# Layer norm, three SAGE graph layers and a GINE layer with residual

A Trainium2 kernel in raw Bass, and a series of changes to it. Each change is traced through the code, then its result is given.

The kernel normalises node rows, runs three SAGE layers through a dense path or an edge-tile path chosen by `spill`, then one GINE layer over edge tiles. In `edge_pass` GpSimd gathers table rows (except in the `count` kind) for each tile of 125 edges into a ring of 10 slots, taking indices from `slot_idx`, and PE aggregates messages with a one-hot matmul into PSUM. In the `gine` kind PE also transposes and mixes edge attributes, VectorE adds the gathered rows into `pre`, and ScalarE applies Gelu into `msg`. Counting semaphores order the engines: `slot_ready` releases gathers, `gathered` releases their readers, `pre_ready` and `msg_ready` pass tiles on, and `agg_done` returns slots. Several semaphores are raised at the start of a pass by the number of free slots, so one formula serves every tile.

## The inputs

The reference program's inputs, by name, type and shape:

~~~text
x: float32 [3125, 128]
src: int32 [53125]
dst: int32 [53125]
edge_attr_128: float32 [53125, 128]
L0_gnn_W1l: float32 [128, 128]
L0_gnn_b1: float32 [128]
L0_gnn_W1r: float32 [128, 128]
L0_gnn_W2l: float32 [128, 128]
L0_gnn_b2: float32 [128]
L0_gnn_W2r: float32 [128, 128]
L0_gnn_W3l: float32 [128, 128]
L0_gnn_b3: float32 [128]
L0_gnn_W3r: float32 [128, 128]
L1_gnn_We1: float32 [128, 128]
L1_gnn_be1: float32 [128]
L1_gnn_We2: float32 [128, 128]
L1_gnn_be2: float32 [128]
L1_gnn_Wu1: float32 [128, 128]
L1_gnn_bu1: float32 [128]
L1_gnn_Wu2: float32 [128, 128]
L1_gnn_bu2: float32 [128]
L1_gnn_eps: float32 [1]
~~~

## The kernel

This version passes the check below. Parts that the changes do not touch are left out, as marked.

~~~python
from contextlib import ExitStack
import numpy as np
import concourse.bass as bass
from concourse import mybir
ALU = mybir.AluOpType
ACT = mybir.ActivationFunctionType
AX = mybir.AxisListType
F32 = mybir.dt.float32
BF16 = mybir.dt.bfloat16
I32 = mybir.dt.int32
F16 = mybir.dt.float16
P = 128
D = 128
BANK = 512
EPS_LN = 1e-5
class Shapes:
    def __init__(self, n_nodes, n_edges):
        self.N, self.E = n_nodes, n_edges
        self.NP = 125
        self.NB = n_nodes // self.NP
        self.EP = 125
        self.TG = 5
# ... lines 23 to 31 left out
RING = 10
SB_RING = 5
PS_RING = 2
def semaphores(nc, ctx, prefix=""):
    taken = []
    def sem(name):
        taken.append(nc.alloc_semaphore(prefix + name))
        return taken[-1]
# ... lines 40 to 46 left out
def gnn_kernel(nc, t, out):
    s = Shapes(t["x"].shape[0], t["src"].shape[0])
    table = nc.dram_tensor("table", (s.N, D), F32, kind="Internal").ap()
    counts = nc.dram_tensor("counts", (s.NB, s.N), F16, kind="Internal").ap()
    lists = {n: nc.dram_tensor("list_" + n, (P, s.NT + RING), dt, kind="Internal").ap()
             for n, dt in (("src_idx", I32), ("dst_abs", F32), ("dst_rel", F32))}
    engines = (nc.sync, nc.gpsimd, nc.scalar, nc.vector, nc.tensor)
    with ExitStack() as ctx:
        k = {}
        def tensors(ctx, **shapes):
            for name, (shape, dt) in shapes.items():
                again = "_2" if name in k else ""
                k[name] = ctx.enter_context(nc.sbuf_tensor(name + again, shape, dt))
        k["ps"] = ctx.enter_context(nc.psum_tensor("ps", [P, 8 * BANK], F32))
# ... lines 61 to 64 left out
        with ExitStack() as first:
            tensors(first, x=([P, s.NB * D], F32), iota=([P, BANK], F32), iota16=([P, BANK], F16),
                    zeros=([P, BANK], BF16), src_idx=([P, s.NT + RING], I32), dst_abs=([P, s.NT], F32),
                    dst_rel=([P, s.NT], F32))
            prepare(nc, s, t, k)
            save_lists(nc, s, k, lists)
            layer_norm(nc, s, k, "ln0")
        with ExitStack() as dense:
# ... lines 73 to 88 left out
            with nc.Else():
# ... lines 90 to 92 left out
                dense_layers(nc, s, k)
        tensors(ctx, src_idx=([P, s.NT + RING], I32), dst_abs=([P, s.NT], F32), dst_rel=([P, s.NT], F32),
                iota=([P, BANK], F32), zeros=([P, BANK], BF16), cnt1=([1, s.N], F32), hT=([P, s.N], F32),
                aT=([P, s.N + s.W], F32), rcntT=([P, s.N], F32), x=([P, s.NB * D], F32),
# ... lines 97 to 99 left out
        load_second(nc, s, t, k, lists)
        def edges(kind, name):
            for first in range(0, s.CH, 4):
                n = min(4, s.CH - first)
                zero_sums(nc, s, k, n)
                edge_pass(nc, s, t, k, table, kind, (first, n), f"{name}g{first}")
                take_sums(nc, s, k, first, n)
        with nc.If(spill):
            for e in engines:
                e.nop()
            edges("count", "cnt")
            take_counts(nc, s, k)
            turn_rows(nc, s, k, table, None, "turn0")
            for layer in (1, 2, 3):
                edges("sage", f"sage{layer}")
                sage_nodes(nc, s, k, table, layer)
        with nc.Else():
# ... lines 117 to 126 left out
        with nc.Else():
            for e in engines:
                e.nop()
            edge_pass(nc, s, t, k, table, "gine", None, "ginew")
        gine_nodes(nc, s, k, out)
def prepare(nc, s, t, k):
    with ExitStack() as ctx:
        def sb(name, shape, dt=F32):
            return ctx.enter_context(nc.sbuf_tensor(name, shape, dt))
# ... lines 136 to 147 left out
        G, T = s.NG, s.TG
        block = ctx.enter_context(nc.Block())
        @block.sync
        def _(sp):
            for n in ("src", "dst"):
                sp.dma_start(ed[n][0:G, :], t[n].rearrange("(g e) -> g e", g=G)).then_inc(edges_in, 16)
            sp.dma_start(k["x"][0:s.NP, :].rearrange("p (b d) -> p b d", d=D),
                         t["x"].rearrange("(b p) d -> p b d", p=s.NP)).then_inc(x_in, 16)
            for n in raw:
                sp.dma_start(raw[n][:, :], t["L0_gnn_" + n]).then_inc(loaded, 16)
            for n in ("b1", "b2", "b3"):
                sp.dma_start(k[n][:, :], t["L0_gnn_" + n].rearrange("(a d) -> a d", a=1)).then_inc(small, 16)
            sp.dma_start(epst[:, :], t["L1_gnn_eps"].rearrange("(a d) -> a d", a=1)).then_inc(small, 16)
            sp.wait_ge(small, 16 * 4)
            sp.wait_ge(x_in, 16)
        @block.gpsimd
        def _(pool):
            nc.gpsimd.iota(iota_i[:, :], pattern=[[1, BANK]], base=0, channel_multiplier=0).then_inc(made, 1)
            nc.gpsimd.memset(k["ident"][:, :], 0.0).then_inc(chain, 1)
            pool.wait_ge(chain, 1)
            nc.gpsimd.affine_select(out=k["ident"][:, :], in_=k["ident"][:, :], compare_op=ALU.not_equal,
                                    fill=1.0, base=0, pattern=[[-1, P]], channel_multiplier=1).then_inc(made, 1)
            nc.gpsimd.memset(k["ones"][:, :], 1.0).then_inc(made, 1)
            nc.gpsimd.memset(k["zeros"][:, :], 0.0).then_inc(made, 1)
        @block.vector
        def _(dve):
            n = [0]
            def step(ins):
                n[0] += 1
                ins.then_inc(ev, 1)
                dve.wait_ge(ev, n[0])
            step(dve.memset(k["src_idx"][:, :], 0))
            dve.wait_ge(edges_in, 32)
            step(dve.tensor_copy(srcf[0:G, :], ed["src"][0:G, :]))
            step(dve.tensor_copy(dstf[0:G, :], ed["dst"][0:G, :]))
            step(dve.tensor_reduce(col[0:G, 0:1], dstf[0:G, :], AX.X, ALU.min))
            step(dve.tensor_reduce(col[0:G, 1:2], dstf[0:G, :], AX.X, ALU.max))
            step(dve.tensor_scalar(relf[0:G, :], dstf[0:G, :], col[0:G, 0:1], None, ALU.subtract))
            step(dve.tensor_scalar(col[0:G, 3:4], col[0:G, 1:2], col[0:G, 0:1], float(s.W), ALU.subtract, ALU.is_ge))
            dve.wait_ge(turned, 1)
            for i, (dst, m) in enumerate((("src_idx", 0), ("dst_abs", 1), ("dst_rel", 2))):
                step(dve.tensor_copy(k[dst][0:s.EP, 0:s.NT].rearrange("p (g j) -> p j g", j=T),
                                     k["ps"][0:s.EP, m * BANK:m * BANK + T * G].rearrange("p (j g) -> p j g", j=T)))
            step(dve.tensor_copy(k["starts"][0:1, :], k["ps"][0:1, 3 * BANK:3 * BANK + G]))
            step(dve.tensor_reduce(viol[0:1, :], k["ps"][0:1, 3 * BANK + G:3 * BANK + 2 * G], AX.X, ALU.max))
            step(dve.tensor_copy(k["spill"][0:1, :], viol[0:1, :]))
            dve.wait_ge(made, 1)
# ... lines 195 to 197 left out
            for i, w in enumerate(raw):
                step(dve.tensor_copy(k[w][:, :], k["ps"][:, 4 * BANK + i * D:4 * BANK + (i + 1) * D]))
            step(dve.tensor_scalar(k["eps1"][:, :], k["ps"][:, 6 * BANK:6 * BANK + 1], 1.0, None, ALU.add))
        @block.tensor
        def _(pe):
            pe.wait_ge(made, 4)
            pe.wait_ge(ev, 7)
            for m, a in enumerate((srcf, dstf, relf)):
                for j in range(T):
                    pe.transpose(k["ps"][0:s.EP, m * BANK + j * G:m * BANK + (j + 1) * G],
                                 a[0:G, j:s.EP * T:T], k["ident"][0:G, 0:G])
            pe.transpose(k["ps"][0:1, 3 * BANK:3 * BANK + G], col[0:G, 0:1], k["ident"][0:G, 0:G])
            pe.transpose(k["ps"][0:1, 3 * BANK + G:3 * BANK + 2 * G], col[0:G, 3:4],
                         k["ident"][0:G, 0:G]).then_inc(turned, 1)
            pe.wait_ge(loaded, 16 * 6)
            for i, w in enumerate(raw):
                pe.transpose(k["ps"][:, 4 * BANK + i * D:4 * BANK + (i + 1) * D], raw[w][:, :], k["ident"][:, :])
            pe.wait_ge(small, 16 * 4)
            pe.matmul(k["ps"][:, 6 * BANK:6 * BANK + 1], k["ones"][0:1, :], epst[0:1, 0:1],
                      start=True, stop=True).then_inc(turned, 1)
def layer_norm(nc, s, k, name):
    with ExitStack() as ctx:
        st = ctx.enter_context(nc.sbuf_tensor(name + "_st", [P, 4, s.NB], F32))
        sq = ctx.enter_context(nc.sbuf_tensor(name + "_sq", [P, s.NB, D], F32))
        sem = semaphores(nc, ctx, name)
        dn, rt = sem("_dn"), sem("_rt")
        block = ctx.enter_context(nc.Block())
        x = k["x"][0:s.NP, :].rearrange("p (b d) -> p b d", d=D)
        h = k["hn"][0:s.NP, :].rearrange("p (b d) -> p b d", d=D)
        q = sq[0:s.NP, :, :]
        def bc(i):
            return st[0:s.NP, i, :].rearrange("p (b a) -> p b a", a=1).to_broadcast([s.NP, s.NB, D])
        @block.vector
        def _(dve):
            n = [0]
            def step(ins):
                n[0] += 1
                ins.then_inc(dn, 1)
                dve.wait_ge(dn, n[0])
            step(dve.tensor_reduce(st[0:s.NP, 0, :], x, AX.X, ALU.add))
            step(dve.tensor_scalar(st[0:s.NP, 1, :], st[0:s.NP, 0, :], 1.0 / D, None, ALU.mult))
            step(dve.tensor_tensor(h, x, bc(1), ALU.subtract))
            step(dve.tensor_tensor(q, h, h, ALU.mult))
            step(dve.tensor_reduce(st[0:s.NP, 2, :], q, AX.X, ALU.add))
            step(dve.tensor_scalar(st[0:s.NP, 3, :], st[0:s.NP, 2, :], 1.0 / D, EPS_LN, ALU.mult, ALU.add))
            dve.wait_ge(rt, 1)
            step(dve.reciprocal(st[0:s.NP, 1, :], st[0:s.NP, 0, :]))
            step(dve.tensor_tensor(q, h, bc(1), ALU.mult))
            step(dve.tensor_scalar(h, q, 0.0, None, ALU.max))
        @block.scalar
        def _(act):
            act.wait_ge(dn, 6)
            act.activation(st[0:s.NP, 0, :], st[0:s.NP, 3, :], ACT.Sqrt).then_inc(rt, 1)
def turn_rows(nc, s, k, table, weight, name):
    with ExitStack() as ctx:
        sem = semaphores(nc, ctx, name)
        turned, kept, mixed, out_ready, stored = sem("t"), sem("k"), sem("m"), sem("o"), sem("s")
        g = ctx.enter_context(nc.sbuf_tensor(name + "_g", [P, s.NB, D], F32))
        block = ctx.enter_context(nc.Block())
        per = BANK // D
        nch = -(-s.NB // per)
        @block.tensor
        def _(pe):
            for c in range(nch):
                for b in range(c * per, min(s.NB, (c + 1) * per)):
                    ins = pe.transpose(k["ps"][:, (c % 7) * BANK + (b % per) * D:(c % 7) * BANK + (b % per) * D + s.NP],
                                       k["hn"][0:s.NP, b * D:(b + 1) * D], k["ident"][0:s.NP, 0:s.NP])
                ins.then_inc(turned, 1)
            if weight:
                for b in range(s.NB):
                    if b % per == 0:
                        pe.wait_ge(kept, nch)
                        if b:
                            pe.wait_ge(out_ready, b // per)
                    o = k["ps"][0:s.NP, (7 * BANK + (b % per) * D):(7 * BANK + (b % per + 1) * D)]
                    pe.matmul(o, k["hT"][:, b * s.NP:(b + 1) * s.NP], k[weight][:, :], start=True, stop=False)
                    ins = pe.matmul(o, k["ones"][0:1, 0:s.NP], k["be1"][0:1, :], start=False, stop=True)
                    if b % per == per - 1 or b == s.NB - 1:
                        ins.then_inc(mixed, 1)
        @block.vector
        def _(dve):
            hT = k["hT"][:, :].rearrange("f (b p) -> f b p", b=s.NB)
            for c in range(nch):
                nb = min(per, s.NB - c * per)
                dve.wait_ge(turned, c + 1)
                dve.tensor_copy(hT[:, c * per:c * per + nb, :],
                                k["ps"][:, (c % 7) * BANK:(c % 7) * BANK + nb * D].rearrange(
                                    "f (b q) -> f b q", q=D)[:, :, 0:s.NP]).then_inc(kept, 1)
            if weight:
                for c in range(nch):
                    nb = min(per, s.NB - c * per)
                    dve.wait_ge(mixed, c + 1)
                    dve.tensor_copy(g[0:s.NP, c * per:c * per + nb, :],
                                    k["ps"][0:s.NP, 7 * BANK:7 * BANK + nb * D].rearrange("p (b d) -> p b d", d=D)).then_inc(out_ready, 1)
        @block.sync
        def _(sp):
            src = k["hn"][0:s.NP, :].rearrange("p (b d) -> p b d", d=D)
            if weight:
                src = g[0:s.NP, :, :]
                sp.wait_ge(out_ready, nch)
            sp.dma_start(table.rearrange("(b p) d -> p b d", p=s.NP), src).then_inc(stored, 16)
            sp.wait_ge(stored, 16)
# ... lines 300 to 303 left out
        def _(pe):
            for c in range(n):
                pe.matmul(k["ps"][:, c * BANK:(c + 1) * BANK], k["zeros"][:, 0:P], k["zeros"][:, :],
                          start=True, stop=False, skip_group_check=True)
# ... lines 308 to 311 left out
        def _(dve):
            for c in range(first, first + n):
                dve.tensor_copy(k["aT"][:, c * BANK:c * BANK + chunk(s, c)],
                                k["ps"][:, (c - first) * BANK:(c - first) * BANK + chunk(s, c)])
def tile_loop(eng, s, step):
    n = s.NT // RING
    with eng.Fori(0, n) as i:
        for j in range(RING):
            step(i, j)
    for j in range(s.NT - n * RING):
        step(n, j)
def ahead(s, i, j, d):
    if isinstance(i, int) and i * RING + j + d >= s.NT:
        return None
    return (i, j + d) if j + d < RING else (i + 1, j + d - RING)
def edge_pass(nc, s, t, k, table, kind, chunks, name):
    windowed = chunks is None
    first, n_ch = chunks or (0, 0)
    W = s.W if windowed else sum(chunk(s, first + c) for c in range(n_ch))
    gine, sage = kind == "gine", kind == "sage"
    R, Z = SB_RING, PS_RING
    OR = R if windowed else 1
    LEAD = RING - OR
    TC = s.TG + 1
    dst = k["dst_rel"] if windowed else k["dst_abs"]
    with ExitStack() as ctx:
        def sb(n, shape, dt=F32):
            return ctx.enter_context(nc.sbuf_tensor(name + n, shape, dt))
        sem = semaphores(nc, ctx, name)
        onehot = sb("_oh", [P, OR, W])
        oh_ready, agg_done, added = sem("_oh_ready"), sem("_agg_done"), sem("_added")
        if kind != "count":
            rows = sb("_rows", [P, RING, D])
            slot_idx = sb("_idx", [P, RING], I32)
            slot_ready, started = sem("_slot_ready"), sem("_started")
            gathered = [sem(f"_gathered{j}") for j in range(RING)]
        if gine:
            ea = sb("_ea", [P, 2, s.TG * D])
# ... lines 350 to 353 left out
            eaT_ps, eaT_ready = sem("_eaT_ps"), sem("_eaT_ready")
            z_ready, pre_ready, msg_ready = sem("_z_ready"), sem("_pre_ready"), sem("_msg_ready")
        def z_ps(j):
            return k["ps"][0:s.EP, (6 + j % Z) * BANK:(6 + j % Z) * BANK + D]
        def t_ps(j):
            return k["ps"][:, (4 + j % Z) * BANK:(4 + j % Z) * BANK + s.EP]
        block = ctx.enter_context(nc.Block())
        if kind != "count":
            @block.gpsimd
            def _(pool):
                def step(i, j):
                    pool.wait_ge(slot_ready, i * RING + j + 1)
                    pool.sem_inc(started, 1)
                    pool.indirect_dma_start(
                        out=rows[0:s.EP, j, :], out_offset=None, in_=table,
                        in_offset=bass.IndirectOffsetOnAxis(ap=slot_idx[0:s.EP, j:j + 1], axis=0),
                    ).then_inc(gathered[j], 16)
                tile_loop(pool, s, step)
        if gine:
            @block.sync
            def _(sp):
                def load(i, h):
                    g = i * 2 + h
                    sp.wait_ge(eaT_ps, g * s.TG + 1)
                    sp.dma_start(ea[0:s.EP, h, :],
                                 t["edge_attr_128"][bass.ds(g * (s.EP * s.TG), s.EP * s.TG), :].rearrange(
                                     "(p j) d -> p (j d)", j=s.TG)).then_inc(ea_in[h], 16)
                with sp.Fori(0, s.NG // 2) as i:
                    for h in range(2):
                        load(i, h)
                load(s.NG // 2, 0)
        @block.vector
        def _(dve):
            dve.sem_inc(oh_ready, OR)
            if windowed:
                dve.memset(k["aT"][:, :], 0.0).then_inc(added, 2)
            def add_window(i, h):
                g = 2 * i + h
                base = dve.value_load(k["starts"][0:1, bass.ds(g, 1)], min_val=0, max_val=s.N - 1)
                window = k["aT"][:, bass.ds(base, s.W)]
                dve.wait_ge(agg_done, (g + 1) * s.TG + OR)
                dve.wait_ge(added, g + 2)
                dve.tensor_tensor(window, window, k["ps"][:, h * BANK:h * BANK + s.W], ALU.add).then_inc(added, 1)
            if gine:
                dve.sem_inc(pre_ready, R)
            if kind != "count":
                dve.tensor_copy(slot_idx[0:s.EP, 0:LEAD], k["src_idx"][0:s.EP, 0:LEAD]).then_inc(slot_ready, LEAD)
            def step(i, j):
                tt = i * RING + j
                dve.wait_ge(agg_done, tt + 1)
                if windowed:
                    dve.tensor_scalar(onehot[0:s.EP, j % OR, :], k["iota"][0:s.EP, 0:W], dst[0:s.EP, bass.ds(tt, 1)],
                                      None, ALU.is_equal).then_inc(oh_ready, 1)
                else:
                    for c in range(n_ch):
                        w = chunk(s, first + c)
                        ins = dve.tensor_scalar(onehot[0:s.EP, 0, c * BANK:c * BANK + w], k["iota"][0:s.EP, 0:w],
                                                float((first + c) * BANK), dst[0:s.EP, bass.ds(tt, 1)],
                                                ALU.add, ALU.is_equal)
                    ins.then_inc(oh_ready, 1)
                if kind != "count":
                    q = (j + LEAD) % RING
                    dve.tensor_copy(slot_idx[0:s.EP, q:q + 1],
                                    k["src_idx"][0:s.EP, bass.ds(tt + LEAD, 1)]).then_inc(slot_ready, 1)
                if gine:
                    dve.wait_ge(z_ready, tt + 1 + Z)
                    dve.wait_ge(gathered[j], (i + 1) * 16)
                    dve.wait_ge(msg_ready, tt + 1)
                    dve.tensor_tensor(pre[0:s.EP, j % R, :], z_ps(j), rows[0:s.EP, j, :],
                                      ALU.add).then_inc(pre_ready, 1)
                if windowed and j == s.TG + 3:
                    add_window(i, 0)
            if not windowed:
                tile_loop(dve, s, step)
            else:
                n = s.NT // RING
                with dve.Fori(0, n) as i:
                    for j in range(RING):
                        step(i, j)
                    add_window(i, 1)
                for j in range(s.NT - n * RING):
                    step(n, j)
                add_window(n, 0)
        if gine:
            @block.scalar
            def _(act):
                act.sem_inc(eaT_ready, R)
                act.sem_inc(msg_ready, R)
                def turn_out(i, j):
                    tt = i * RING + j
                    act.wait_ge(eaT_ps, tt + 1 + TC)
                    act.copy(eaT[:, j % R, 0:s.EP], t_ps(j)).then_inc(eaT_ready, 1)
                def step(i, j):
                    tt = i * RING + j
                    act.wait_ge(pre_ready, tt + 1 + R)
                    act.wait_ge(agg_done, tt + 1)
                    act.activation(msg[0:s.EP, j % R, :], pre[0:s.EP, j % R, :], ACT.Gelu).then_inc(msg_ready, 1)
                    a = ahead(s, i, j, 3)
                    if a:
                        turn_out(*a)
                for j in range(3):
                    turn_out(0, j)
                tile_loop(act, s, step)
        @block.tensor
        def _(pe):
            pe.sem_inc(agg_done, OR)
            if gine:
                pe.sem_inc(eaT_ps, TC)
                pe.sem_inc(z_ready, Z)
            def turn(i, j):
                tt = i * RING + j
                if j % s.TG == 0:
                    pe.wait_ge(ea_in[j // s.TG], (i + 1) * 16)
                pe.wait_ge(eaT_ready, tt + 1 + R - Z)
                pe.transpose(t_ps(j), ea[0:s.EP, j // s.TG, (j % s.TG) * D:(j % s.TG + 1) * D],
                             k["ident"][0:s.EP, 0:s.EP]).then_inc(eaT_ps, 1)
            def mix(i, j):
                tt = i * RING + j
                pe.wait_ge(eaT_ready, tt + 1 + R)
                pe.wait_ge(pre_ready, tt + 1 + R - Z)
                pe.matmul(z_ps(j), eaT[:, j % R, 0:s.EP], k["We1"][:, :], start=True, stop=True).then_inc(z_ready, 1)
            def step(i, j):
                tt = i * RING + j
                if gine:
                    a = ahead(s, i, j, 3)
                    if a:
                        turn(*a)
                    a = ahead(s, i, j, 2)
                    if a:
                        mix(*a)
                if windowed and j % s.TG == 0:
                    pe.wait_ge(added, 2 * i + j // s.TG + 1)
                pe.wait_ge(oh_ready, tt + 1 + OR)
                if gine:
                    pe.wait_ge(msg_ready, tt + 1 + R)
                    message = msg[0:s.EP, j % R, :]
                elif sage:
                    pe.wait_ge(gathered[j], (i + 1) * 16)
                    message = rows[0:s.EP, j, :]
                else:
                    message = k["ones"][0:s.EP, :]
                if windowed:
                    h = j // s.TG
                    ins = pe.matmul(k["ps"][:, h * BANK:h * BANK + s.W], message, onehot[0:s.EP, j % OR, :],
                                    start=j % s.TG == 0, stop=j % s.TG == s.TG - 1)
                else:
                    for c in range(n_ch):
                        w = chunk(s, first + c)
                        ins = pe.matmul(k["ps"][:, c * BANK:c * BANK + w], message,
                                        onehot[0:s.EP, j % OR, c * BANK:c * BANK + w],
                                        start=False, stop=False, skip_group_check=True)
                ins.then_inc(agg_done, 1)
            if gine:
                for j in range(3):
# ... lines 508 to 511 left out
def take_counts(nc, s, k):
    with ExitStack() as ctx:
# ... lines 514 to 516 left out
        def _(dve):
            dve.tensor_copy(k["cnt1"][0:1, :], k["aT"][0:1, 0:s.N]).then_inc(done, 1)
            dve.wait_ge(done, 1)
            dve.tensor_scalar(k["aT"][:, 0:s.N], k["aT"][:, 0:s.N], 1.0, None, ALU.max).then_inc(done, 1)
            dve.wait_ge(done, 2)
            dve.reciprocal(k["rcntT"][:, :], k["aT"][:, 0:s.N]).then_inc(done, 1)
            dve.wait_ge(done, 3)
def sage_nodes(nc, s, k, table, layer):
    last = layer == 3
    with ExitStack() as ctx:
# ... lines 527 to 535 left out
        def _(dve):
            for c in range(s.CH):
                dve.tensor_tensor(cols("aT", c), cols("aT", c), cols("rcntT", c), ALU.mult).then_inc(mean_ready, 1)
            for q in range(nq):
                nb = min(per, s.NB - q * per)
                dve.wait_ge(turned, q + 1)
                src = k["ps"][0:s.NP, q * BANK:q * BANK + nb * D]
                dve.tensor_copy(k["hn"][0:s.NP, q * BANK:q * BANK + nb * D], src).then_inc(rows_ready, 1)
        @block.tensor
        def _(pe):
            for c in range(s.CH):
                pe.wait_ge(mean_ready, c + 1)
                pe.matmul(cols("ps", c), k[f"W{layer}l"][:, :], cols("aT", c), start=True, stop=False)
                pe.matmul(cols("ps", c), k[f"W{layer}r"][:, :], cols("hT", c), start=False, stop=True).then_inc(mixed, 1)
            pe.wait_ge(new_ready, s.CH)
            for q in range(nq):
                for b in range(q * per, min(s.NB, (q + 1) * per)):
                    ins = pe.transpose(k["ps"][0:s.NP, b * D:(b + 1) * D], k["hT"][:, b * s.NP:(b + 1) * s.NP], k["ident"][:, :])
                ins.then_inc(turned, 1)
        @block.scalar
        def _(act):
            for c in range(s.CH):
                act.wait_ge(mixed, c + 1)
                act.activation(cols("hT", c), cols("ps", c), ACT.Identity if last else ACT.Relu,
                               bias=k[f"b{layer}c"][:, 0:1]).then_inc(new_ready, 1)
        if not last:
            @block.sync
            def _(sp):
                sp.wait_ge(rows_ready, nq)
                sp.dma_start(table.rearrange("(b p) d -> p b d", p=s.NP), k["hn"][0:s.NP, :].rearrange("p (b d) -> p b d", d=D)).then_inc(stored, 16)
                sp.wait_ge(stored, 16)
def gine_nodes(nc, s, k, out):
    with ExitStack() as ctx:
# ... lines 569 to 578 left out
        def _(dve):
            for c in range(s.CH):
                dve.wait_ge(msg_mixed, c + 1)
                dve.scalar_tensor_tensor(out=cols("rcntT", c), in0=cols("hT", c), scalar=k["eps1"][:, 0:1],
                                         in1=cols("ps", c), op0=ALU.mult, op1=ALU.add).then_inc(u_ready, 1)
            for q in range(nq):
                w = min(per, s.NB - q * per) * D
                dve.wait_ge(y_mixed, q + 1)
                dve.tensor_tensor(k["x"][0:s.NP, q * BANK:q * BANK + w], k["x"][0:s.NP, q * BANK:q * BANK + w],
                                  k["ps"][0:s.NP, q * BANK:q * BANK + w], ALU.add).then_inc(y_ready, 1)
# ... lines 589 to 605 left out
        def _(act):
            for c in range(s.CH):
                act.wait_ge(v_mixed, c + 1)
                act.activation(cols("hT", c), cols("ps", c), ACT.Gelu, bias=k["bu1"][:, 0:1]).then_inc(v_ready, 1)
        @block.sync
        def _(sp):
            sp.wait_ge(y_ready, nq)
            sp.dma_start(out.rearrange("(b p) d -> p b d", p=s.NP),
                         k["x"][0:s.NP, :].rearrange("p (b d) -> p b d", d=D)).then_inc(stored, 16)
            sp.wait_ge(stored, 16)
def save_lists(nc, s, k, lists):
    with ExitStack() as ctx:
# ... lines 618 to 620 left out
        def _(sp):
            sp.dma_start(lists["src_idx"][:, :], k["src_idx"][:, :]).then_inc(stored, 16)
            for n in ("dst_abs", "dst_rel"):
                sp.dma_start(lists[n][0:s.EP, 0:s.NT], k[n][0:s.EP, :]).then_inc(stored, 16)
            sp.wait_ge(stored, 48)
def load_second(nc, s, t, k, lists):
    with ExitStack() as ctx:
        sem = semaphores(nc, ctx)
        loaded, made = sem("second_loaded"), sem("second_made")
        iota_i = ctx.enter_context(nc.sbuf_tensor("iota_i2", [P, BANK], I32))
        block = ctx.enter_context(nc.Block())
        @block.sync
        def _(sp):
            sp.dma_start(k["src_idx"][:, :], lists["src_idx"][:, :]).then_inc(loaded, 16)
            for n in ("dst_abs", "dst_rel"):
                sp.dma_start(k[n][0:s.EP, :], lists[n][0:s.EP, 0:s.NT]).then_inc(loaded, 16)
            sp.dma_start(k["x"][0:s.NP, :].rearrange("p (b d) -> p b d", d=D),
                         t["x"].rearrange("(b p) d -> p b d", p=s.NP)).then_inc(loaded, 16)
            for n in ("We1", "We2", "Wu1", "Wu2"):
                sp.dma_start(k[n][:, :], t["L1_gnn_" + n]).then_inc(loaded, 16)
            for n in ("b1", "b2", "b3"):
                sp.dma_start(k[n + "c"][:, :], t["L0_gnn_" + n].rearrange("(d a) -> d a", a=1)).then_inc(loaded, 16)
            sp.dma_start(k["bu1"][:, :], t["L1_gnn_bu1"].rearrange("(d a) -> d a", a=1)).then_inc(loaded, 16)
            for n in ("be1", "be2", "bu2"):
                sp.dma_start(k[n][:, :], t["L1_gnn_" + n].rearrange("(a d) -> a d", a=1)).then_inc(loaded, 16)
            sp.wait_ge(loaded, 16 * 15)
        @block.gpsimd
        def _(pool):
            nc.gpsimd.iota(iota_i[:, :], pattern=[[1, BANK]], base=0, channel_multiplier=0).then_inc(made, 1)
            nc.gpsimd.memset(k["zeros"][:, :], 0.0)
            pool.wait_ge(made, 1)
            nc.gpsimd.tensor_copy(k["iota"][:, :], iota_i[:, :])
# ... lines 653 to 656 left out
        def _(dve):
            dve.tensor_tensor(k["x"][0:s.NP, :], k["x"][0:s.NP, :], k["hn"][0:s.NP, :], ALU.add)
def dense_keys(nc, s, t, k):
    main, half, tail = s.DG // 2, s.EP * s.DT, s.EP
    with ExitStack() as ctx:
        def sb(name, shape, dt=F32):
            return ctx.enter_context(nc.sbuf_tensor("dk_" + name, shape, dt))
# ... lines 664 to 679 left out
        def _(sp):
            for n in ("src", "dst"):
                sp.dma_start(raw[n, "m"][:, :], t[n][0:main * 2 * half].rearrange("(g e) -> g e", g=main)
                             ).then_inc(loaded, 16)
                sp.dma_start(raw[n, "t"][:, :], t[n][main * 2 * half:s.E].rearrange("(a e) -> a e", a=1)
                             ).then_inc(loaded, 16)
        @block.vector
        def _(dve):
            def step(ins):
                n_main[0] += 1
                ins.then_inc(ev, 1)
                dve.wait_ge(ev, n_main[0])
            dve.wait_ge(loaded, 64)
            for part, groups in (("m", 2), ("t", 1)):
                src, dst, qi, q, r, fix, key = (w[n, part][:, :] for n in ("src", "dst", "qi", "q", "r", "fix", "key"))
                step(dve.tensor_copy(src, raw["src", part][:, :]))
                step(dve.tensor_copy(dst, raw["dst", part][:, :]))
                step(dve.tensor_scalar(r, src, -float(s.NP // 2), 1.0 / s.NP, ALU.add, ALU.mult))
                step(dve.tensor_copy(qi, r))
                step(dve.tensor_copy(q, qi))
                step(dve.scalar_tensor_tensor(out=r, in0=q, scalar=-float(s.NP), in1=src, op0=ALU.mult, op1=ALU.add))
                step(dve.tensor_scalar(fix, r, float(s.NP), None, ALU.is_ge))
                step(dve.tensor_tensor(q, q, fix, ALU.add))
                step(dve.scalar_tensor_tensor(out=r, in0=fix, scalar=-float(s.NP), in1=r, op0=ALU.mult, op1=ALU.add))
                step(dve.tensor_scalar(fix, r, 0.0, None, ALU.is_lt))
                step(dve.tensor_tensor(q, q, fix, ALU.subtract))
                step(dve.scalar_tensor_tensor(out=r, in0=fix, scalar=float(s.NP), in1=r, op0=ALU.mult, op1=ALU.add))
                e = ends[part]
                for h in range(groups):
                    n = half if part == "m" else tail
                    d = w["dst", part][:, h * n:(h + 1) * n]
                    step(dve.tensor_reduce(e[:, h:h + 1], d, AX.X, ALU.min))
                    step(dve.tensor_reduce(e[:, 2 + h:3 + h], d, AX.X, ALU.max))
                    kk = w["key", part][:, h * n:(h + 1) * n]
                    step(dve.tensor_scalar(kk, d, e[:, h:h + 1], float(s.NB), ALU.subtract, ALU.mult))
                    step(dve.tensor_tensor(kk, kk, w["q", part][:, h * n:(h + 1) * n], ALU.add))
            n_main.append(n_main[0])
# ... lines 717 to 726 left out
            G = s.DG
            step(dve.memset(viol[:, :, :], 0.0))
            lo, hi = row[:, 0, :], row[:, 1, :]
            step(dve.tensor_tensor(viol[:, 0, :], hi, lo, ALU.subtract))
            step(dve.tensor_scalar(viol[:, 0, :], viol[:, 0, :], float(s.DW), None, ALU.is_ge))
            step(dve.tensor_tensor(viol[:, 1, 0:G], lo[:, 1:G + 1], hi[:, 0:G], ALU.is_lt))
            step(dve.tensor_tensor(viol[:, 4, 0:G], lo[:, 1:G + 1], lo[:, 0:G], ALU.subtract))
            step(dve.tensor_scalar(steps[:, 0:G], viol[:, 4, 0:G], float(s.NB), None, ALU.mult))
            n_main.append(n_main[0])
            step(dve.tensor_copy(k["dstarts"][:, :], lo))
            step(dve.tensor_scalar(viol[:, 2, 0:G], viol[:, 4, 0:G], float(s.DW), None, ALU.is_ge))
            step(dve.tensor_tensor(viol[:, 5, 0:G - 1], lo[:, 2:G + 1], hi[:, 0:G - 1], ALU.is_le))
            step(dve.tensor_scalar(viol[:, 3, 0:1], lo[:, 0:1], 0.0, None, ALU.is_gt))
            step(dve.tensor_scalar(viol[:, 3, 1:2], lo[:, G:G + 1], float(s.N - s.DW), None, ALU.is_lt))
            step(dve.tensor_reduce(top[:, 0:1], viol[:, 0:4, :].rearrange("a b c -> a (b c)"), AX.X, ALU.max))
            step(dve.tensor_reduce(top[:, 1:2], viol[:, 5, :], AX.X, ALU.max))
            step(dve.tensor_tensor(top[:, 0:1], top[:, 0:1], top[:, 1:2], ALU.max))
            step(dve.tensor_copy(top[:, 1:2], k["spill"][:, :]))
            step(dve.tensor_tensor(top[:, 0:1], top[:, 0:1], top[:, 1:2], ALU.max))
            step(dve.tensor_copy(k["spill"][:, :], top[:, 0:1]))
            dve.wait_ge(turned, 2)
# ... lines 748 to 769 left out
def build_adjacency(nc, s, k):
    U = 4
    CREDIT = U - 1
    EVEN = s.NP + s.NP % 2
    cols = s.NB * s.DW
    G = s.DG
    with ExitStack() as ctx:
        sem = semaphores(nc, ctx, "adj_")
        keys = ctx.enter_context(nc.sbuf_tensor("key_onehot", [P, U, s.DT, cols], F16))
        lows = ctx.enter_context(nc.sbuf_tensor("low_onehot", [P, U, s.DT, P], F16))
        nexts = ctx.enter_context(nc.sbuf_tensor("next_onehot", [P, U, s.DT, s.NB], F16))
        iota_i = ctx.enter_context(nc.sbuf_tensor("iota_i3", [P, BANK], I32))
        iota = ctx.enter_context(nc.sbuf_tensor("iota_16", [P, BANK], F16))
# ... lines 783 to 796 left out
        def _(pool):
            pool.iota(iota_i[:, :], pattern=[[1, BANK]], base=0, channel_multiplier=0).then_inc(made, 1)
            pool.wait_ge(made, 1)
            pool.tensor_copy(iota[:, :], iota_i[:, :]).then_inc(made, 1)
            pool.memset(lows[:, :, :, EVEN:P - 1], 0.0)
            pool.memset(lows[:, :, :, P - 1:P], 1.0).then_inc(made, 1)
        @block.vector
        def _(dve):
            def group(i, gg):
                g = U * i + gg
                dve.wait_ge(summed, g + 1)
                for j in range(tiles(g)):
                    tt = g * s.DT + j
                    dve.tensor_scalar(keys[0:s.EP, gg, j, :], iota[0:s.EP, 0:cols], k["key"][0:s.EP, bass.ds(tt, 1)],
                                      None, ALU.is_equal)
                    ins = dve.tensor_scalar(lows[0:s.EP, gg, j, 0:EVEN], iota[0:s.EP, 0:EVEN],
                                            k["low"][0:s.EP, bass.ds(tt, 1)], None, ALU.is_equal)
                if not (isinstance(g, int) and g == 0):
                    wide = [s.EP, s.DT, s.NB]
                    ins = dve.tensor_tensor(
                        nexts[0:s.EP, gg, :, :],
                        iota[0:s.EP, 0:s.NB].rearrange("p (a b) -> p a b", a=1).to_broadcast(wide),
                        k["next_key"][0:s.EP, bass.ds((g - 1) * s.DT, s.DT)].rearrange(
                            "p (j a) -> p j a", a=1).to_broadcast(wide), ALU.is_equal)
                ins.then_inc(onehots, 1)
# ... lines 822 to 842 left out
        def _(act):
            act.sem_inc(kept, U)
            def group(i, gg):
                g = U * i + gg
                start = act.value_load(k["dstarts"][0:1, bass.ds(g, 1)], min_val=0, max_val=s.N - 1)
                act.wait_ge(summed, g + 1 + CREDIT)
                act.wait_ge(kept, g + U)
                act.copy(k["adj"][:, :, bass.ds(start, s.DW)],
                         k["ps"][:, bank(gg):bank(gg) + cols].rearrange("p (w b) -> p b w", b=s.NB)).then_inc(kept, 1)
            group_loop(act, group)
def dense_counts(nc, s, k, counts):
    with ExitStack() as ctx:
        sem = semaphores(nc, ctx, "dc_")
        c16 = ctx.enter_context(nc.sbuf_tensor("c16", [s.NB, s.N], F16))
        one16 = ctx.enter_context(nc.sbuf_tensor("one16", [s.NB, 1], F16))
# ... lines 858 to 860 left out
        def _(sp):
            sp.dma_start(counts.rearrange("(a b) n -> a b n", a=1), k["adj"][P - 1:P, :, 0:s.N]).then_inc(stored, 16)
            sp.wait_ge(stored, 16)
            sp.dma_start(c16[:, :], counts).then_inc(loaded, 16)
        @block.vector
        def _(dve):
            dve.memset(one16[:, :], 1.0).then_inc(made, 1)
            dve.wait_ge(done, 1)
            dve.tensor_scalar(k["rcnt"][0:s.NP, :], k["ps"][0:s.NP, 0:s.NB], 1.0, None, ALU.max).then_inc(made, 1)
            dve.wait_ge(made, 2)
            dve.reciprocal(k["rcnt"][0:s.NP, :], k["rcnt"][0:s.NP, :])
        @block.tensor
        def _(pe):
            pe.wait_ge(made, 1)
            pe.wait_ge(loaded, 16)
            for b in range(s.NB):
                ins = pe.matmul(k["ps"][0:s.NP, b:b + 1], c16[:, b * s.NP:(b + 1) * s.NP], one16[:, :],
                                start=True, stop=True)
            ins.then_inc(done, 1)
def count_row(nc, s, k, counts):
    with ExitStack() as ctx:
        sem = semaphores(nc, ctx, "cr_")
        c16 = ctx.enter_context(nc.sbuf_tensor("c16r", [s.NB, s.N], F16))
        one16 = ctx.enter_context(nc.sbuf_tensor("one16r", [s.NB, 1], F16))
# ... lines 885 to 887 left out
        def _(sp):
            sp.dma_start(c16[:, :], counts).then_inc(loaded, 16)
        @block.vector
        def _(dve):
            dve.memset(one16[:, :], 1.0).then_inc(made, 1)
            for c in range(s.CH):
                dve.wait_ge(done, c + 1)
                dve.tensor_copy(k["cnt1"][0:1, c * BANK:c * BANK + chunk(s, c)],
                                k["ps"][0:1, c * BANK:c * BANK + chunk(s, c)])
        @block.tensor
        def _(pe):
            pe.wait_ge(made, 1)
            pe.wait_ge(loaded, 16)
            for c in range(s.CH):
                pe.matmul(k["ps"][0:1, c * BANK:c * BANK + chunk(s, c)], one16[:, :],
                          c16[:, c * BANK:c * BANK + chunk(s, c)], start=True, stop=True).then_inc(done, 1)
def dense_layers(nc, s, k):
    per = BANK // D
    NQ = -(-s.NB // per)
    L = 3
    with ExitStack() as ctx:
        def sb(name, shape, dt=F32):
            return ctx.enter_context(nc.sbuf_tensor(name, shape, dt))
# ... lines 911 to 921 left out
        D_BANK, O_BANK, T_BANK, R_BANK = (0, 1), 2, 3, 4
# ... lines 923 to 991 left out
        def _(act):
# ... lines 993 to 1001 left out
            def split_high(l, q):
                if l:
                    act.wait_ge(summed, l * NQ)
                    act.wait_ge(h_ready, (l - 1) * NQ + q + 1)
                act.copy(part(0, q), rows(k["hn"], q)).then_inc(high, 1)
            for q in range(NQ):
                split_high(0, q)
# ... lines 1009 to 1026 left out
        def _(dve):
# ... lines 1028 to 1042 left out
            for l in range(1, L + 1):
                for q in range(NQ):
# ... lines 1045 to 1062 left out
                    count[0] += 1
                    dve.wait_ge(scaled, count[0])
                    dve.tensor_scalar(rows(k["hn"], q), rows(k["hn"], q), 0.0, None, ALU.max).then_inc(h_ready, 1)
                    if ends:
                        for c in range(2, NQ - 1):
# ... lines 1068 to 1072 left out
        def _(pool):
            for l in range(L):
                for q in range(NQ):
                    n = l * NQ + q
                    pool.wait_ge(rest1, n + 1)
                    pool.tensor_copy(part(1, q), rest_rows(q)).then_inc(mid, 1)
                    pool.wait_ge(mid, n + 1)
                    pool.tensor_tensor(part(2, q), rest_rows(q), part(1, q), ALU.subtract).then_inc(low, 1)
INPUTS = ("x", "src", "dst", "edge_attr_128", "L0_gnn_W1l", "L0_gnn_b1", "L0_gnn_W1r", "L0_gnn_W2l", "L0_gnn_b2",
          "L0_gnn_W2r", "L0_gnn_W3l", "L0_gnn_b3", "L0_gnn_W3r", "L1_gnn_We1", "L1_gnn_be1", "L1_gnn_We2",
          "L1_gnn_be2", "L1_gnn_Wu1", "L1_gnn_bu1", "L1_gnn_Wu2", "L1_gnn_bu2", "L1_gnn_eps")
def kernel(**inputs):
# ... lines 1085 to 1088 left out
    for name in INPUTS:
        a = np.ascontiguousarray(inputs[name])
        arrays["in_" + name] = a
        t[name] = nc.dram_tensor("in_" + name, a.shape, mybir.dt.from_np(a.dtype), kind="ExternalInput").ap()
    out = nc.dram_tensor("out", inputs["x"].shape, F32, kind="ExternalOutput").ap()
# ... lines 1094 to 1097 left out
~~~

## The check

Each version is built for the chip and then run in the instruction-level simulator with its race detector on. The run must end, and the outputs must be finite and agree with the reference within bounds. A version can fail by a data race (a PSUM bank conflict among them), a semaphore race, a deadlock, NaN or inf, wrong values, a read of memory that it has not written, or a refusal by the build. The simulator fills memory that was never written with NaN and refuses most reads of bytes that still belong to an earlier tile.

## Change 1, to the kernel above

~~~diff
--- before.py
+++ after.py
@@ -396,7 +396,7 @@
                 dve.tensor_tensor(window, window, k["ps"][:, h * BANK:h * BANK + s.W], ALU.add).then_inc(added, 1)
             if gine:
                 dve.sem_inc(pre_ready, R)
-            if kind != "count":
+            if sage:
                 dve.tensor_copy(slot_idx[0:s.EP, 0:LEAD], k["src_idx"][0:s.EP, 0:LEAD]).then_inc(slot_ready, LEAD)
             def step(i, j):
                 tt = i * RING + j
~~~

This change restricts the VectorE copy that fills the first `LEAD` columns of `slot_idx`, with its `slot_ready` increment of `LEAD`, to the `sage` kind. Two things are to be checked: whether in the `gine` pass those columns are written before `indirect_dma_start` reads them, and whether `slot_ready` still reaches, and stands for, each count `i * RING + j + 1` GpSimd waits on.

In the windowed `gine` pass `LEAD` is 5, and `slot_idx` is taken anew by `sb("_idx", [P, RING], I32)`. The remaining writer is VectorE's per-tile copy into `q = (j + LEAD) % RING`. Step 0 writes column 5, step 1 column 6, and column 0 first comes up in step 5. Step 0 is let through by `dve.wait_ge(agg_done, tt + 1)`, because PE's `pe.sem_inc(agg_done, OR)` already gives 5.

That copy raises `slot_ready` from 0 to 1. GpSimd waits for `i * RING + j + 1`, which is 1 for tile 0, and then issues `indirect_dma_start` with `slot_idx[0:s.EP, j:j + 1]`, column 0. Nothing in this pass has written column 0, so its bytes are unwritten or still an earlier tensor's, and the read fails the check.

The counts do arrive, one per tile, but count tt + 1 stands for column (tt + 5) % 10 rather than tt % 10. VectorE cannot reach step 5 before this read, since step 0 waits for `gathered[j]`. On a chip the gather would take arbitrary row numbers.

Verdict: it reads memory that it has not written, or goes out of bounds.

Result: the version read memory that it had not written, or went out of bounds.

~~~text
RuntimeError: Attempt to read data for sbuf tensor ginew_idx (id: 149) accessed memory that's potentially conflicting with
  - turn3_g (line 255, 
~~~

## Change 2, to the kernel above

~~~diff
--- before.py
+++ after.py
@@ -418,7 +418,6 @@
                 if gine:
                     dve.wait_ge(z_ready, tt + 1 + Z)
                     dve.wait_ge(gathered[j], (i + 1) * 16)
-                    dve.wait_ge(msg_ready, tt + 1)
                     dve.tensor_tensor(pre[0:s.EP, j % R, :], z_ps(j), rows[0:s.EP, j, :],
                                       ALU.add).then_inc(pre_ready, 1)
                 if windowed and j == s.TG + 3:
~~~

This change removes VectorE's wait on `msg_ready` before the add that writes `pre[0:s.EP, j % R, :]` in the `gine` pass. Two things are to be checked: whether VectorE's earlier wait on `agg_done` implies that the Gelu of tile `tt - R` has finished reading that `pre` slot, and whether this holds for both values of `OR`, windowed and chunked.

PE's step for tile tt executes `pe.wait_ge(msg_ready, tt + 1 + R)` before the matmul that raises `agg_done`. ScalarE starts `msg_ready` at `R`, 5, and adds one per Gelu; PE starts `agg_done` at `OR`. The Trainium skill (TensorE: Matmul & The Clock Gate) states that matmuls end in program order and that ScalarE's queue is strict FIFO, so each count names a last finished tile.

VectorE's step opens with `dve.wait_ge(agg_done, tt + 1)`. With `OR` 5 this requires tt - 4 aggregations, through tile tt - 5. PE's wait for that tile was `msg_ready` at (tt - 5) + 1 + 5 = tt + 1, exactly the count the removed line asked for. Slot `j % R` was last read by the Gelu of tile tt - 5, since 10 is a multiple of 5. Tiles 0 to 4 have no earlier reader.

With `OR` 1 the same wait requires tt aggregations, through tile tt - 1, hence `msg_ready` at tt + 5. That count includes tile tt - 5. Loop and tail both form `tt = i * RING + j`, so the write to `pre` stays ordered throughout.

Verdict: it passes the check.

Result: the version passed the check.

## Change 3, on top of change 2

~~~diff
--- before.py
+++ after.py
@@ -396,7 +396,7 @@
                 dve.tensor_tensor(window, window, k["ps"][:, h * BANK:h * BANK + s.W], ALU.add).then_inc(added, 1)
             if gine:
                 dve.sem_inc(pre_ready, R)
-            if kind != "count":
+            if sage:
                 dve.tensor_copy(slot_idx[0:s.EP, 0:LEAD], k["src_idx"][0:s.EP, 0:LEAD]).then_inc(slot_ready, LEAD)
             def step(i, j):
                 tt = i * RING + j
@@ -411,7 +411,7 @@
                                                 float((first + c) * BANK), dst[0:s.EP, bass.ds(tt, 1)],
                                                 ALU.add, ALU.is_equal)
                     ins.then_inc(oh_ready, 1)
-                if kind != "count":
+                if sage:
                     q = (j + LEAD) % RING
                     dve.tensor_copy(slot_idx[0:s.EP, q:q + 1],
                                     k["src_idx"][0:s.EP, bass.ds(tt + LEAD, 1)]).then_inc(slot_ready, 1)
@@ -444,12 +444,16 @@
                     act.copy(eaT[:, j % R, 0:s.EP], t_ps(j)).then_inc(eaT_ready, 1)
                 def step(i, j):
                     tt = i * RING + j
+                    act.wait_ge(agg_done, tt + 1)
+                    q = (j + LEAD) % RING
+                    act.copy(slot_idx[0:s.EP, q:q + 1],
+                             k["src_idx"][0:s.EP, bass.ds(tt + LEAD, 1)]).then_inc(slot_ready, 1)
                     act.wait_ge(pre_ready, tt + 1 + R)
-                    act.wait_ge(agg_done, tt + 1)
                     act.activation(msg[0:s.EP, j % R, :], pre[0:s.EP, j % R, :], ACT.Gelu).then_inc(msg_ready, 1)
                     a = ahead(s, i, j, 3)
                     if a:
                         turn_out(*a)
+                act.copy(slot_idx[0:s.EP, 0:LEAD], k["src_idx"][0:s.EP, 0:LEAD]).then_inc(slot_ready, LEAD)
                 for j in range(3):
                     turn_out(0, j)
                 tile_loop(act, s, step)
~~~

This change moves the `gine` pass's `slot_idx` copies, initial and per tile, with their `slot_ready` increments, from VectorE to ScalarE, waiting on `agg_done` before each per-tile copy. Two things are to be checked: whether that `agg_done` count implies that the gather which last read column `q` has finished, and whether ScalarE's new order of copies and waits lets every engine keep advancing.

Column `q = (j + LEAD) % RING` takes tile tt + `LEAD`, so its previous tile is tt - `OR`. PE starts `agg_done` at `OR`, so tt + 1 means tile tt - `OR` is aggregated. That matmul waited for its Gelu, the Gelu for `pre_ready`, and VectorE's add for `gathered[j]` at `(i + 1) * 16`. The Trainium skill (DMA: Bandwidth & Descriptors) states that only the full 16 means all data landed, so the last gather from `q` has ended. ScalarE alone now raises `slot_ready`, by `LEAD` and then one per tile, so count tt + 1 covers tile tt.

Windowed, ScalarE's first wait at tile tt needs PE's step tt - 5. That step mixes tile tt - 3, whose `turn_out` ran in ScalarE's step tt - 6, and uses the Gelu of tile tt - 5. With `OR` 1, PE's step tt - 1 needs `turn_out` of tile tt + 1, from step tt - 2, and the Gelu of tile tt - 1.

The `pre_ready` wait needs tile tt's index, copied `LEAD` steps before or in the initial copy, and its `turn_out`, from step tt - 3 or from the three calls in front of `tile_loop`. Every need lies earlier in ScalarE's order, so no circle forms.

Verdict: it passes the check.

Result: the version passed the check.

## Change 4, on top of change 3

~~~diff
--- before.py
+++ after.py
@@ -242,8 +242,7 @@
             step(dve.tensor_scalar(st[0:s.NP, 3, :], st[0:s.NP, 2, :], 1.0 / D, EPS_LN, ALU.mult, ALU.add))
             dve.wait_ge(rt, 1)
             step(dve.reciprocal(st[0:s.NP, 1, :], st[0:s.NP, 0, :]))
-            step(dve.tensor_tensor(q, h, bc(1), ALU.mult))
-            step(dve.tensor_scalar(h, q, 0.0, None, ALU.max))
+            step(dve.scalar_tensor_tensor(out=h, in0=h, scalar=0.0, in1=bc(1), op0=ALU.max, op1=ALU.mult))
         @block.scalar
         def _(act):
             act.wait_ge(dn, 6)
@@ -396,7 +395,7 @@
                 dve.tensor_tensor(window, window, k["ps"][:, h * BANK:h * BANK + s.W], ALU.add).then_inc(added, 1)
             if gine:
                 dve.sem_inc(pre_ready, R)
-            if sage:
+            if kind != "count":
                 dve.tensor_copy(slot_idx[0:s.EP, 0:LEAD], k["src_idx"][0:s.EP, 0:LEAD]).then_inc(slot_ready, LEAD)
             def step(i, j):
                 tt = i * RING + j
@@ -453,7 +452,6 @@
                     a = ahead(s, i, j, 3)
                     if a:
                         turn_out(*a)
-                act.copy(slot_idx[0:s.EP, 0:LEAD], k["src_idx"][0:s.EP, 0:LEAD]).then_inc(slot_ready, LEAD)
                 for j in range(3):
                     turn_out(0, j)
                 tile_loop(act, s, step)
~~~

This change returns the initial `slot_idx` copy to VectorE, leaving the `gine` per-tile copies on ScalarE, and merges `layer_norm`'s last two steps into one `scalar_tensor_tensor`. Two things are to be checked: whether every `slot_ready` count GpSimd waits for implies that its column is written, whichever engine increments first, and whether the in-place maximum-then-multiply on `h` equals the former multiply-then-maximum.

In the windowed `gine` pass two engines now raise `slot_ready`: VectorE by 5 with its copy of columns 0 to 4, and ScalarE by 1 per tile. ScalarE's step 0 copy writes column 5. Before it stand three `turn_out` calls, which wait on `eaT_ps`, and `act.wait_ge(agg_done, tt + 1)` at 1, already met by PE's starting 5. None of these waits depends on VectorE's initial copy, which itself queues behind the `aT` memset.

GpSimd's first wait is `slot_ready` at 1. VectorE's 5 can satisfy it, and so can ScalarE's 1 alone. In the second case the gather of tile 0 reads column 0 while only column 5 is written. ScalarE adds no more until `pre_ready` reaches 6, but one is enough: the increment is not ordered after the wait it can wrongly satisfy, which is a semaphore race.

In `layer_norm`, `bc(1)` is the reciprocal of the root of a mean square plus `EPS_LN`, so it is positive. Multiplying by a positive factor commutes with the maximum against 0, and `out` and `in0` name the same elements. This place holds.

Verdict: it fails with a semaphore race.

Result: the version failed with a semaphore race.

~~~text
SemaphoreRace: Activation (I-10084) increments semaphore 103:ginew_slot_ready from 5 to 6 and is not ordered after Pool (I-9701)'s wait for it >= 1, which can be met by DVE (I-9839) (incremented it to 5) and also by this update: on hardware the wait may pass after either.
~~~

## Change 5, to the kernel above

~~~diff
--- before.py
+++ after.py
@@ -445,8 +445,11 @@
                     act.copy(eaT[:, j % R, 0:s.EP], t_ps(j)).then_inc(eaT_ready, 1)
                 def step(i, j):
                     tt = i * RING + j
+                    act.wait_ge(agg_done, tt + 1)
+                    q = (j + LEAD) % RING
+                    act.copy(slot_idx[0:s.EP, q:q + 1],
+                             k["src_idx"][0:s.EP, bass.ds(tt + LEAD, 1)]).then_inc(slot_ready, 1)
                     act.wait_ge(pre_ready, tt + 1 + R)
-                    act.wait_ge(agg_done, tt + 1)
                     act.activation(msg[0:s.EP, j % R, :], pre[0:s.EP, j % R, :], ACT.Gelu).then_inc(msg_ready, 1)
                     a = ahead(s, i, j, 3)
                     if a:
~~~

This change adds to ScalarE's `gine` step a per-tile copy into `slot_idx` column `q` with a `slot_ready` increment, after an earlier `agg_done` wait, with VectorE's copy kept. Two things are to be checked: whether all writes to column `q` are ordered against each other and its gathers, and whether `slot_ready` at `i * RING + j + 1` implies that column `j` holds its tile's indices.

VectorE's step 0 waits for `agg_done` at 1, copies tile 5's indices into column 5 and raises `slot_ready` from 5 to 6. That releases GpSimd's gather of tile 5, which reads column 5. ScalarE's step 0 also waits for `agg_done` at 1, met by PE's starting count of 5, and writes column 5. In general `agg_done` at tt + 1 covers tile tt - 5, the column's previous tile; it says nothing of tile tt + 5, whose gather VectorE's copy has just released. ScalarE does not wait on `gathered[5]` here, so its write and that gather's read are unordered. The two engines' writes to column 5 are unordered as well.

The two writers store equal values, but the count is a second fault. Both step 0 copies together bring `slot_ready` to 7, and GpSimd's wait for tile 6 is 7. Column 6 belongs to step 1, so that gather may read an unwritten column. The race on column 5 is met first, because ScalarE's copy writes the column before its completion adds the surplus increment.

Verdict: it fails with a data race.

Result: the version failed with a data race.

~~~text
RaceCondition: Single-core race (core 0)
WRITE(ginew_idx) without proper synchronization with prior op READ(ginew_idx) that updates ginew_gathered5 to 16, but this WRITE only waited on ginew_gathered5 >= 0 since its last clear or decrement (21 increments before that are not counted).
Prior Instruction I-9903 :  PL DMACopy out=[dt.float32@ginew_rows_set+640:[[1280, 125], [1, 128]]] in=[dt.float32@table_set:[[128, 3125], [1, 128]], dt.int32@ginew_idx_set+5:[[10, 125], [1, 1]], R[Pool_last_index_9901]] queue=qPoolDynamic mode=Copy oob_is_err=True cce_op=AluOpType.bypass single_packet=False ant_dge_precooked=False  update:S[ginew_gathered5]+=16
Current Instruction I-10312 : ACT TensorCopy out=[dt.int32@ginew_idx_set+5:[[10, 125], [1, 1]]] in=[dt.int32@src_idx_2_set:R[Activation_tmp_10317][[435, 125], [1, 1]]]  update:S[ginew_slot_ready]++1
~~~

## Change 6, on top of change 3

~~~diff
--- before.py
+++ after.py
@@ -242,8 +242,7 @@
             step(dve.tensor_scalar(st[0:s.NP, 3, :], st[0:s.NP, 2, :], 1.0 / D, EPS_LN, ALU.mult, ALU.add))
             dve.wait_ge(rt, 1)
             step(dve.reciprocal(st[0:s.NP, 1, :], st[0:s.NP, 0, :]))
-            step(dve.tensor_tensor(q, h, bc(1), ALU.mult))
-            step(dve.tensor_scalar(h, q, 0.0, None, ALU.max))
+            step(dve.scalar_tensor_tensor(out=h, in0=h, scalar=0.0, in1=bc(1), op0=ALU.max, op1=ALU.mult))
         @block.scalar
         def _(act):
             act.wait_ge(dn, 6)
@@ -411,13 +410,14 @@
                                                 float((first + c) * BANK), dst[0:s.EP, bass.ds(tt, 1)],
                                                 ALU.add, ALU.is_equal)
                     ins.then_inc(oh_ready, 1)
-                if sage:
+                if kind != "count":
                     q = (j + LEAD) % RING
                     dve.tensor_copy(slot_idx[0:s.EP, q:q + 1],
                                     k["src_idx"][0:s.EP, bass.ds(tt + LEAD, 1)]).then_inc(slot_ready, 1)
                 if gine:
                     dve.wait_ge(z_ready, tt + 1 + Z)
                     dve.wait_ge(gathered[j], (i + 1) * 16)
+                    dve.wait_ge(msg_ready, tt + 1)
                     dve.tensor_tensor(pre[0:s.EP, j % R, :], z_ps(j), rows[0:s.EP, j, :],
                                       ALU.add).then_inc(pre_ready, 1)
                 if windowed and j == s.TG + 3:
~~~

This change merges `layer_norm`'s last two steps into one `scalar_tensor_tensor`, restores VectorE's `msg_ready` wait, and enables VectorE's per-tile `slot_idx` copy for `gine`, with ScalarE's copies kept. Two things are to be checked: whether the merged step leaves in `h` the same values as before, and whether `slot_idx` writes are mutually ordered and each `slot_ready` count matches the columns written.

In `layer_norm`, `st[0:s.NP, 1, :]` holds the reciprocal of the root of a mean square plus `EPS_LN`, a positive number. The merged step takes the maximum of `h` and 0, then multiplies by `bc(1)`. A positive factor commutes with that maximum, and each element of `h` is read and written at the same place, so the values stay.

ScalarE's initial copy writes columns 0 to 4 and adds 5 to `slot_ready`. VectorE's step 0 passes `dve.wait_ge(agg_done, tt + 1)` on PE's starting 5, copies into column 5 and adds 1. Up to there VectorE has waited on nothing that follows ScalarE's copy. GpSimd's first wait, `slot_ready` at 1, can therefore be met by VectorE's 1 alone, and the gather of tile 0 would read column 0 unwritten. That is a semaphore race.

ScalarE's step 0 also writes column 5 and adds 1, unordered with VectorE's copy, so writes collide and counts double. The semaphore race is met first, since it needs VectorE's copy alone, while ScalarE's step copy is queued behind three `turn_out` waits on transposes.

Verdict: it fails with a semaphore race.

Result: the version failed with a semaphore race.

~~~text
SemaphoreRace: DVE (I-10014) increments semaphore 103:ginew_slot_ready from 5 to 6 and is not ordered after Pool (I-9861)'s wait for it >= 1, which can be met by Activation (I-10291) (incremented it to 5) and also by this update: on hardware the wait may pass after either.
~~~
